# A change to a kernel

A Trainium2 kernel in raw Bass. Each change is traced through the code before it is run; then its result is given, and at the end why.

## The inputs

From the reference program:

~~~python
kernel_name = 'mk_xattn_seq_d2_seqx_r8_2ecdf2'
~~~

The reference program's inputs, by name, type and shape:

~~~text
x: float32 [64, 128, 128]
ctx_1024: float32 [64, 77, 128]
mask_Bx1xSxS2_ff0: float32 [64, 1, 128, 77]
mask_1x1xSxS2_ff0: float32 [1, 1, 128, 77]
mask_1xSxS2_bk1: bool [1, 128, 77]
L0_xattn_ln1_w: float32 [128]
L0_xattn_ln2_w: float32 [128]
L0_xattn_Wq: float32 [128, 1024]
L0_xattn_Wk: float32 [128, 256]
L0_xattn_Wv: float32 [128, 256]
L0_xattn_Wo: float32 [1024, 128]
L0_xattn_Wgate: float32 [128, 512]
L0_xattn_Wup: float32 [128, 512]
L0_xattn_Wdown: float32 [512, 128]
L1_xattn_position_encoding: float32 [1, 512, 128]
L1_xattn_content_bias: float32 [16, 64]
L1_xattn_position_bias: float32 [16, 64]
L1_xattn_segment_encoding: float32 [2, 16, 64]
L1_xattn_segment_bias: float32 [16, 64]
L1_xattn_Wq: float32 [128, 16, 64]
L1_xattn_Wk: float32 [128, 16, 64]
L1_xattn_Wv: float32 [128, 16, 64]
L1_xattn_Wr: float32 [128, 16, 64]
L1_xattn_Wo: float32 [128, 16, 64]
L1_xattn_ln1_gamma: float32 [128]
L1_xattn_ln1_beta: float32 [128]
L1_xattn_W1: float32 [128, 512]
L1_xattn_b1: float32 [512]
L1_xattn_W2: float32 [512, 128]
L1_xattn_b2: float32 [128]
L1_xattn_ln2_gamma: float32 [128]
L1_xattn_ln2_beta: float32 [128]
~~~

## The kernel

This version passes the check below. Parts that the changes do not touch are left out, as marked.

~~~python
from contextlib import ExitStack
import concourse.bass as bass
from concourse import mybir
F32 = mybir.dt.float32
U8 = mybir.dt.uint8
ALU = mybir.AluOpType
ACT = mybir.ActivationFunctionType
AX = mybir.AxisListType
B, S, C, H = 64, 128, 77, 128
NH, D = 16, 64
CC = NH // 2
GKV = 4
FF = 512
FC = FF // 128
J = S + C - 1
CW1 = C + 1
BANKS = [(0, 6), (6, 11), (11, 16)]
# ... lines 18 to 21 left out
EPS0, EPS1 = 1e-6, 1e-12
def at_least(eng, sem, value):
    if isinstance(value, int) and value <= 0:
        return
    eng.wait_ge(sem, value)
def upto_last(count):
    return min(count, B) if isinstance(count, int) else count
# ... lines 29 to 33 left out
        sp.nop(nofuse=True)
def by_pairs(eng, first, end, step):
    with eng.Fori(first // 2, end // 2) as half:
        for k in range(2):
            step(2 * half + (first % 2 + k), (first + k) % 2)
def active(b):
    return not isinstance(b, int) or 0 <= b < B
def steady_and_last(eng, step):
    for t in range(3):
        step(t, t % 2)
    by_pairs(eng, 3, B - 3, step)
    for t in range(B - 3, B + 2):
        step(t, t % 2)
def bcast_mid(ap, n):
    return ap.unsqueeze(1).to_broadcast([ap.shape[0], n, ap.shape[1]])
def bcast_last(ap, n):
    return ap.unsqueeze(2).to_broadcast([ap.shape[0], ap.shape[1], n])
def layer0(nc, d, x1T, ident, ps, halfneg):
    with ExitStack() as ctx:
        def sb(name, shape, dt=F32):
            return ctx.enter_context(nc.sbuf_tensor("l0_" + name, shape, dt))
# ... lines 55 to 58 left out
        wo = sb("wo", [128, CC, H])
# ... lines 60 to 64 left out
        XC = [sb(f"XC{p}", [128, 2, H]) for p in range(2)]
        XT = [sb(f"XT{p}", [128, S]) for p in range(2)]
        CT = [sb(f"CT{p}", [128, C]) for p in range(2)]
# ... lines 68 to 72 left out
        rstd = [sb(f"rstd{p}", [128, 2]) for p in range(2)]
# ... lines 74 to 76 left out
        VA = [sb(f"VA{p}", [C, GKV, D]) for p in range(2)]
# ... lines 78 to 82 left out
        P = sb("P", [128, NH, C])
        MX = sb("MX", [128, NH])
        PT = sb("PT", [C, NH, S])
        RS = sb("RS", [128, NH])
        AT = sb("AT", [128, CC, S])
# ... lines 88 to 96 left out
        HT = sb("HT", [128, FC, S])
# ... lines 98 to 107 left out
        s_ready, s_masked, s_max, s_centred, p_ready = (sem(n) for n in ("s_ready", "s_masked", "s_max", "s_centred", "p_ready"))
        pt_ready, pt_out = sem("pt_ready"), sem("pt_out")
        sum_ready, sum_inv, p_normed = sem("sum_ready"), sem("sum_inv"), sem("p_normed")
        pv_ready, at_out, wo_ready, xp_ready = sem("pv_ready"), sem("at_out"), sem("wo_ready"), sem("xp_ready")
# ... lines 112 to 117 left out
        def _(sp):
            def load(b, p):
                dma_after(sp, squared, b - 1)
                dma_after(sp, q_ready, 2 * (b - 1))
                dma_after(sp, kv_ready, b - 1)
                sp.dma_start(XC[p][:, 0, :], d["x"][b, :, :]).then_inc(x_in[p], 16)
                sp.dma_start(XC[p][0:C, 1, :], d["ctx"][b, :, :]).then_inc(x_in[p], 16)
                sp.dma_start(XT[p][:, :], d["xT"][b, :, :]).then_inc(x_in[p], 16)
                sp.dma_start(CT[p][:, :], d["ctxT"][:, b, :]).then_inc(x_in[p], 16)
# ... lines 127 to 154 left out
        def _(pe):
# ... lines 156 to 172 left out
            def weigh_values(m, p, k):
                pe.wait_ge(pt_out, 4 * m + 2 + 2 * k)
                for u in range(2):
                    g = 2 * k + u
                    mm = nc.tensor.matmul(ps[64 * u:64 * u + 64, 6 + k, :], VA[p][:, g, :],
                                          PT[:, 4 * g:4 * g + 4, :].rearrange("c n q -> c (n q)"), start=True, stop=True)
                mm.then_inc(pv_ready, 1)
# ... lines 180 to 191 left out
            def scores(f):
# ... lines 193 to 201 left out
            def project_out(m):
                pe.wait_ge(at_out, 2 * (m + 1))
                at_least(pe, hnt_out, m)
                for c in range(CC):
                    mm = nc.tensor.matmul(ps[:, 5, 0:H], AT[:, c, :], wo[:, c, :], start=(c == 0), stop=(c == CC - 1))
                mm.then_inc(wo_ready, 1)
            def transpose_normed(e):
                pe.wait_ge(hn_ready, e + 1)
                nc.tensor.transpose(ps[:, 5, 0:S], HN[:, :], ident[:, :]).then_inc(hnt_ready, 1)
# ... lines 211 to 217 left out
            def up(e):
                for k in range(FC):
                    mm = nc.tensor.matmul(ps[:, 4, k * S:(k + 1) * S], wgu[:, FF + k * 128:FF + (k + 1) * 128], HNT[:, :],
                                          start=True, stop=True)
                mm.then_inc(up_ready, 1)
            def down(e, p):
                pe.wait_ge(ht_ready, e + 1)
                for k in range(FC):
                    nc.tensor.matmul(ps[:, 3, 0:S], wd[:, k, :], HT[:, k, :], start=(k == 0), stop=False)
                nc.tensor.matmul(ps[:, 3, 0:S], XP[p][:, :], ident[:, :], start=False, stop=True).then_inc(down_ready, 1)
# ... lines 228 to 261 left out
        def _(act):
            def probs_evict(m):
                at_least(act, pv_ready, 2 * m)
                for g, bank in enumerate((6, 7, 0, 1)):
                    act.wait_ge(pt_ready, 4 * m + g + 1)
                    nc.scalar.copy(PT[:, 4 * g:4 * g + 4, :], ps[0:C, bank, :].rearrange("c (n q) -> c n q", n=4)).then_inc(pt_out, 1)
            def attn_evict(m):
                at_least(act, wo_ready, m)
                for k in range(2):
                    act.wait_ge(pv_ready, 2 * m + k + 1)
                    nc.scalar.copy(AT[:, 4 * k:4 * k + 4, :], ps[:, 6 + k, :].rearrange("c (n q) -> c n q", n=4)).then_inc(at_out, 1)
# ... lines 273 to 282 left out
            def normed_evict(e):
                act.wait_ge(hnt_ready, e + 1)
                at_least(act, up_ready, e)
                nc.scalar.copy(HNT[:, :], ps[:, 5, 0:S]).then_inc(hnt_out, 1)
# ... lines 287 to 290 left out
            def exps(f, k):
                act.wait_ge(s_centred, 2 * f + k + 1)
                nc.scalar.activation(P[:, 8 * k:8 * k + 8, :], P[:, 8 * k:8 * k + 8, :], ACT.Exp).then_inc(p_ready, 1)
# ... lines 294 to 333 left out
        def _(dve):
# ... lines 335 to 347 left out
            def normalise(f):
# ... lines 349 to 410 left out
            for p in range(2):
                last = nc.vector.memset(XC[p][:, :, :], 0.0)
# ... lines 413 to 423 left out
            nc.vector.tensor_scalar(wd[:, :, :], wd[:, :, :], 0.5, None, ALU.mult).then_inc(w_scaled, 1)
            steady_and_last(dve, step)
        @block.gpsimd
        def _(pool):
            def centre(f):
                for k in range(2):
                    pool.wait_ge(s_max, 2 * f + k + 1)
                    nc.gpsimd.tensor_tensor(P[:, 8 * k:8 * k + 8, :], P[:, 8 * k:8 * k + 8, :],
                                            bcast_last(MX[:, 8 * k:8 * k + 8], C), ALU.subtract).then_inc(s_centred, 1)
            def rope_cos(f):
                pool.wait_ge(q_out, 2 * (f + 1))
                at_least(pool, qt_ready, 2 * f)
                nc.gpsimd.tensor_tensor(QA[:, :, :], QE[:, :].rearrange("p (n d) -> p n d", d=D), bcast_mid(rope_q[:, 0:D], NH),
                                        ALU.mult).then_inc(q_cos, 1)
            def rope_sum(f):
                pool.wait_ge(q_cos, f + 1)
                pool.wait_ge(q_sin, f + 1)
                nc.gpsimd.tensor_tensor(QA[:, :, :], QA[:, :, :], QB[:, :, :], ALU.add).then_inc(q_roped, 1)
            def rope_keys(f):
# ... lines 443 to 451 left out
                nc.gpsimd.tensor_tensor(kb[:, :, h:], k[:, :, 0:h], bcast_mid(rope_k[:, D + h:], GKV), ALU.mult).then_inc(k_parts, 1)
                pool.wait_ge(k_parts, f + 1)
                nc.gpsimd.tensor_tensor(KA[:, :], KA[:, :], KB[:, :], ALU.add).then_inc(k_roped, 1)
            def rstd_x(f, p):
# ... lines 456 to 458 left out
                nc.gpsimd.tensor_tensor(rstd[p][:, :], ms[:, :], halfneg[:, 0:2], ALU.pow).then_inc(rstd_ready, 1)
# ... lines 460 to 480 left out
def prepare1(nc, d, t, ident, ones, ps):
    MT, GM, WT, U, DW, DC, ctxT = t["MT"], t["GM"], t["WT"], t["U"], t["DW"], t["DC"], t["ctxT"]
    with ExitStack() as ctx:
        def sb(name, shape, dt=F32):
            return ctx.enter_context(nc.sbuf_tensor("pr_" + name, shape, dt))
# ... lines 486 to 511 left out
        def _(pe):
# ... lines 513 to 527 left out
            pe.wait_ge(r_out, 2 * CC)
# ... lines 529 to 574 left out
        def _(dve):
            dve.wait_ge(w_in, 96)
            nc.vector.memset(U[:, :, :], 0.0).then_inc(dse_out, 0 + 1)
            nc.vector.tensor_tensor(dse[:, :], se1, se0, ALU.subtract).then_inc(small_out, 1)
            dve.wait_ge(small_out, 1)
            nc.vector.tensor_tensor(pr[:, 0, :], sbias, se0, ALU.mult)
            nc.vector.tensor_tensor(pr[:, 1, :], sbias, dse[:, :], ALU.mult).then_inc(small_out, 1)
            for c in range(CC):
                dve.wait_ge(r_ready, c + 1)
                nc.vector.tensor_scalar(rS[:, c, :], ps[:, c, 0:J], se0[:, c:c + 1], None, ALU.add).then_inc(rs_out, 1)
                nc.vector.tensor_copy(rT[:, c, :], ps[:, c, 0:J]).then_inc(r_out, 1)
            for c in range(CC):
                dve.wait_ge(r_out, c + 1)
                nc.vector.tensor_scalar(rT[:, c, :], rT[:, c, :], pb[:, c:c + 1], None, ALU.mult).then_inc(r_out, 1)
            s = 0
            for table in (GM, WT):
                for n in range(NH):
                    dve.wait_ge(step_ready, s + 1)
                    nc.vector.tensor_scalar(table[:, n, :], ps[:, s % 8, 0:J], SCALE, None, ALU.mult).then_inc(step_out, 1)
                    s += 1
            for g in range(4):
                dve.wait_ge(step_ready, s + 1)
                first = 8 * (g // 2) + g % 2
                nc.vector.tensor_scalar(MT[:, first:first + 7:2, :], ps[:, s % 8, :].rearrange("p (n h) -> p n h", n=4), SCALE, None,
                                        ALU.mult).then_inc(step_out, 1)
                s += 1
            for table in (cw, DW):
                for u in range(2):
                    dve.wait_ge(step_ready, s + 1)
                    nc.vector.tensor_scalar(table[:, u:NH:2], ps[:, s % 8, 0:CC], SCALE, None, ALU.mult).then_inc(step_out, 1)
                    s += 1
            for u in range(2):
                dve.wait_ge(step_ready, s + 1)
                nc.vector.tensor_scalar(bc[:, u:NH:2], ps[:, s % 8, 0:CC], SCALE, None, ALU.mult)
                nc.vector.tensor_scalar(DC[:, u:NH:2], ps[:, s % 8, CC:2 * CC], SCALE, None, ALU.mult).then_inc(step_out, 1)
                s += 1
            dve.wait_ge(step_out, s)
            nc.vector.tensor_tensor(WT[:, :, :], WT[:, :, :], bcast_last(bc[:, :], J), ALU.add).then_inc(consts, 1)
# ... lines 613 to 619 left out
def position_terms(nc, t, bd, x1T, ps):
    GM, WT, U = t["GM"], t["WT"], t["U"]
    with ExitStack() as ctx:
        def sb(name, shape, dt=F32):
            return ctx.enter_context(nc.sbuf_tensor("pt_" + name, shape, dt))
# ... lines 625 to 629 left out
        stored = [sem(f"stored{p}") for p in range(2)]
        block = ctx.enter_context(nc.Block())
        def loop(eng, step):
            step(0, 0)
            step(1, 1)
            by_pairs(eng, 2, S // 2, step)
        @block.scalar
        def _(act):
            def step(k, p):
                at_least(act, g_ready, 3 * (k - 1))
                nc.scalar.copy(xq[p][:, :, :], x1T[:, :, bass.ds(2 * k, 2)].rearrange("p b s -> p s b")).then_inc(xq_ready, 1)
            loop(act, step)
        @block.tensor
        def _(pe):
            def step(k, p):
                pe.wait_ge(xq_ready, k + 1)
                at_least(pe, w_added, 3 * (k - 1))
                for g, (a, z) in enumerate(BANKS):
                    nc.tensor.matmul(ps[:, 3 * p + g, 0:(z - a) * CW1], xq[p][:, :, :].rearrange("p s b -> p (s b)"),
                                     GM[:, a:z, bass.ds(S - 2 - 2 * k, CW1)], start=True, stop=True).then_inc(g_ready, 1)
            loop(pe, step)
        @block.vector
        def _(dve):
            def step(k, p):
                at_least(dve, stored[p], 16 * (k - p))
                for g, (a, z) in enumerate(BANKS):
                    dve.wait_ge(g_ready, 3 * k + g + 1)
                    nc.vector.tensor_tensor(ev[p][:, a:z, :], ps[:, 3 * p + g, 0:(z - a) * CW1].rearrange("p (n c) -> p n c", c=CW1),
                                            WT[:, a:z, bass.ds(S - 2 - 2 * k, CW1)], ALU.add).then_inc(w_added, 1)
            loop(dve, step)
        @block.gpsimd
        def _(pool):
            def step(k, p):
                pool.wait_ge(w_added, 3 * k + 3)
                nc.gpsimd.tensor_tensor(ev[p][:, :, :], ev[p][:, :, :], U[:, :, :], ALU.add).then_inc(u_added, 1)
            loop(pool, step)
        @block.sync
        def _(sp):
            def step(k, p):
                dma_after(sp, u_added, k + 1)
                for s in range(2):
                    sp.dma_start(bd[:, 2 * k + s, :], ev[p][64 * s:64 * s + 64, :, :].rearrange("b n c -> b (n c)")).then_inc(stored[p], 16)
            loop(sp, step)
            for p in range(2):
                sp.wait_ge(stored[p], 32 * (S // 4))
def layer1(nc, d, t, bd, out, x1T, ident, ps, halfneg):
    MT, DW, DC, ctxT = t["MT"], t["DW"], t["DC"], t["ctxT"]
    with ExitStack() as ctx:
        def sb(name, shape, dt=F32):
            return ctx.enter_context(nc.sbuf_tensor("l1_" + name, shape, dt))
        def sem(name):
            return ctx.enter_context(nc.semaphore("l1_" + name))
        wv = sb("wv", [128, NH * D])
        wo = sb("wo", [128, CC, H])
        w1 = sb("w1", [128, FF])
        w2 = sb("w2", [128, FC, H])
        b1 = sb("b1", [128, FC])
        rows = sb("rows", [128, 5, H])
        seg8 = sb("seg8", [128, C], U8)
        seg = sb("seg", [128, C])
        nm = sb("nm", [128, C])
        XT = [sb(f"XT{p}", [128, S]) for p in range(2)]
        CT = [sb(f"CT{p}", [128, C]) for p in range(2)]
        BD = [sb(f"BD{p}", [128, NH, CW1]) for p in range(2)]
        DS = sb("DS", [128, NH])
        T = sb("T", [128, NH, C])
        Z = sb("Z", [128, NH, 2, C])
        X1 = [sb(f"X1{p}", [128, H]) for p in range(2)]
        VA = [sb(f"VA{p}", [C, NH, D]) for p in range(2)]
        P = sb("P", [128, NH, C])
        MX = sb("MX", [128, NH])
        PT = sb("PT", [C, NH, S])
        RS = sb("RS", [128, NH])
        AT = sb("AT", [128, CC, S])
        Y = sb("Y", [128, 2, H])
        st = sb("st", [128, 2, 6])
        mv = sb("mv", [128, 2, 2])
        ve = sb("ve", [128, 2])
# ... lines 708 to 714 stand in the diff
        w_in = sem("w_in")
# ... lines 716 to 722 stand in the diff
        NW = 8
        block = ctx.enter_context(nc.Block())
        @block.sync
        def _(sp):
            def load(b, p):
                dma_after(sp, e["t_ready"], b - 1)
                v = bd[b, :, :].rearrange("(k s) e -> s k e", s=2)
                for s in range(2):
                    w = NH * CW1 - 1
                    sp.dma_start(BD[p][s:128:2, :, :].rearrange("q n c -> q (n c)")[:, 0:w], v[s, :, 1 - s:1 - s + w]).then_inc(bd_in[p], 16)
            load(0, 0)
            load(1, 1)
            for tile, n in ((wv, "wv1"), (w1, "w1"), (b1, "b1"), (seg8, "seg"), (nm, "cmask")):
                sp.dma_start(tile[:, :], d[n]).then_inc(w_in, 16)
# ... lines 737 to 766 stand in the diff
                    at_least(pe, e["s_added"], 3 * f)
                for k in range(3):
                    if part == 1:
                        pe.wait_ge(e["z_out"], 3 * f + k + 1)
                    a, z = Z_HEADS[3 * part + k]
                    for n in range(a, z):
                        w = 2 * C
# ... lines 774 to 817 stand in the diff
                else:
                    pe.wait_ge(e["s_added"], 3 * f)
# ... lines 820 to 878 stand in the diff
                if part == 0:
                    at_least(act, e["s_ready"], 3 * f)
                for k in range(3 * part, 3 * part + 3):
                    a, z = Z_HEADS[k]
                    act.wait_ge(e["z_ready"], 3 * f + k + 1)
# ... lines 884 to 898 stand in the diff
                for k in range(FC):
                    last = nc.scalar.activation(HT[:, k, :], ps[:, 6, k * S:(k + 1) * S], ACT.Relu, bias=b1[:, k:k + 1])
                last.then_inc(e["ht_out"], 1)
            def values_evict(f, p):
# ... lines 903 to 972 stand in the diff
                nc.vector.tensor_tensor(T[:, :, :], T[:, :, :], BD[p][:, :, 0:C], ALU.add).then_inc(e["t_ready"], 1)
            def add_max(f):
                at_least(dve, e["pt_ready"], 4 * f)
                at_least(dve, e["s_centred"], 3 * f)
                dve.wait_ge(e["t_ready"], f + 1)
                for k, (a, z) in enumerate(BANKS):
                    dve.wait_ge(e["s_ready"], 3 * f + k + 1)
                    nc.vector.tensor_tensor(P[:, a:z, :], ps[:, k, 0:(z - a) * C].rearrange("p (n c) -> p n c", c=C),
# ... lines 981 to 1048 stand in the diff
                    nc.gpsimd.tensor_tensor(P[:, a:z, :], P[:, a:z, :], bcast_last(MX[:, a:z], C), ALU.subtract) \
                        .then_inc(e["s_centred"], 1)
            def segments(f):
# ... lines 1052 to 1089 stand in the diff
            return ctx.enter_context(nc.sbuf_tensor(name, shape, dt))
        ps = ctx.enter_context(nc.psum_tensor("ps", [128, 8, BANK], F32))
        bd = nc.dram_tensor("bd_scratch", [B, S, NH * CW1], F32, kind="Internal").ap()
        ident = sb("ident", [128, 128])
        ones = sb("ones", [128, 128])
        halfneg = sb("halfneg", [128, 2])
        x1T = sb("x1T", [128, B, S])
        c_in = ctx.enter_context(nc.semaphore("c_in"))
        with nc.Block() as block:
            @block.sync
            def _(sp):
                sp.dma_start(ident[:, :], d["ident"]).then_inc(c_in, 16)
                sp.wait_ge(c_in, 16)
            @block.vector
            def _(dve):
                nc.vector.memset(ones[:, :], 1.0)
                nc.vector.memset(halfneg[:, :], -0.5)
        layer0(nc, d, x1T, ident, ps, halfneg)
        t = {"MT": sb("MT", [128, NH, H]), "DW": sb("DW", [128, NH]), "DC": sb("DC", [128, NH]), "ctxT": sb("ctxT", [128, B, C])}
        with nc.sbuf_tensor("GM", [128, NH, J], F32) as GM, nc.sbuf_tensor("WT", [128, NH, J], F32) as WT, \
                nc.sbuf_tensor("U", [128, NH, CW1], F32) as U:
            t.update(GM=GM, WT=WT, U=U)
            prepare1(nc, d, t, ident, ones, ps)
            position_terms(nc, t, bd, x1T, ps)
        layer1(nc, d, t, bd, out, x1T, ident, ps, halfneg)
def layouts(i):
# ... lines 1116 to 1124 left out
    d["mask"] = a["mask_Bx1xSxS2_ff0"].reshape(B, S, C)
    d["cmask"] = a["mask_1x1xSxS2_ff0"].reshape(S, C)
    d["seg"] = a["mask_1xSxS2_bk1"].reshape(S, C)
    d["wq0"] = a[L0 + "Wq"].reshape(H, NH, D)[:, order].reshape(H, NH * D)
    d["wkv0"] = np.concatenate([a[L0 + "Wk"], a[L0 + "Wv"]], axis=1)
    d["wo0"] = a[L0 + "Wo"].reshape(NH, D, H)[order].reshape(CC, 128, H).transpose(1, 0, 2)
    d["wgu"] = np.concatenate([a[L0 + "Wgate"], a[L0 + "Wup"]], axis=1)
    d["wd"] = a[L0 + "Wdown"].reshape(FC, 128, H).transpose(1, 0, 2)
    d["lns"] = np.stack([a[L0 + "ln1_w"], a[L0 + "ln2_w"]], axis=1)
    d["wqT"] = a[L1 + "Wq"].reshape(H, CC, 128).transpose(2, 1, 0)
    d["wkT"] = a[L1 + "Wk"].reshape(H, CC, 128).transpose(2, 1, 0)
    d["wr1"] = a[L1 + "Wr"].reshape(H, NH * D)
# ... lines 1137 to 1139 left out
    d["small"] = np.stack([s.reshape(CC, 128).T for s in small], axis=1)
    d["wv1"] = a[L1 + "Wv"].reshape(H, NH * D)
    d["wo1"] = a[L1 + "Wo"].reshape(H, CC, 128).transpose(2, 1, 0)
    d["w1"] = a[L1 + "W1"]
    d["w2"] = a[L1 + "W2"].reshape(FC, 128, H).transpose(1, 0, 2)
    d["b1"] = a[L1 + "b1"].reshape(FC, 128).T
    d["rows"] = np.stack([a[L1 + n] for n in ("ln1_gamma", "ln1_beta", "b2", "ln2_gamma", "ln2_beta")])
    inv = (1.0 / 10000.0 ** (np.arange(0, D, 2, dtype=np.float32) / np.float32(D))).astype(np.float32)
    ang = np.arange(S, dtype=np.float32)[:, None] * inv[None, :]
# ... lines 1149 to 1151 left out
    d["ident"] = np.eye(128, dtype=np.float32)
    return {k: np.ascontiguousarray(v) for k, v in d.items()}
def kernel(**inputs):
# ... lines 1155 to 1162 left out
    out = nc.dram_tensor("out_0_dram", (B, S, H), F32, kind="ExternalOutput").ap()
# ... lines 1164 to 1166 left out
~~~

## The check

Each version is built for the chip and then run in the instruction-level simulator with its race detector on. The run must end, and the outputs must be finite and agree with the reference within bounds. A version can fail by a data race, a semaphore race, a deadlock, NaN or inf, wrong values, a read of memory that it has not written, or a refusal by the build. The simulator fills memory that was never written with NaN and refuses most reads of bytes that still belong to an earlier tile.

## Change 1, to the kernel above

~~~diff
--- before.py
+++ after.py
@@ -708,7 +708,7 @@
         rs = sb("rs", [128, 2])
         NRM = sb("NRM", [128, 2, H])
         Z1 = sb("Z1", [128, H])
-        ZB = sb("ZB", [128, H])
+        ZB = [sb(f"ZB{p}", [128, H]) for p in range(2)]
         ZT = sb("ZT", [128, S])
         HT = sb("HT", [128, FC, S])
         OUT = [sb(f"OUT{p}", [128, H]) for p in range(2)]
@@ -716,7 +716,7 @@
         bd_in = [sem(f"bd_in{p}") for p in range(2)]
         stored = [sem(f"stored{p}") for p in range(2)]
         names = ("seg_ready xt_ready dd_ready ds_ready t_seg bd_masked t_ready z_ready z_out v_ready v_out s_ready s_added s_max "
-                 "s_centred p_ready pt_ready pt_out pt_out_v sum_ready sum_inv p_normed pv_ready at_out wo_ready "
+                 "s_centred p_ready pt_ready pt_out sum_ready sum_inv p_normed pv_ready at_out wo_ready "
                  "y_ready stat1 var1 rstd1 nrm1 z1_ready zb_ready zt_ready zt_out h_ready ht_out down_ready "
                  "w_ready stat2 var2 rstd2 nrm2 out_ready").split()
         e = {n: sem(n) for n in names}
@@ -737,30 +737,30 @@
             sp.dma_start(wo[:, :, :], d["wo1"]).then_inc(w_in, 16)
             sp.dma_start(w2[:, :, :], d["w2"]).then_inc(w_in, 16)
             sp.dma_start(rows[:, :, :], d["rows"].partition_broadcast(128)).then_inc(w_in, 16)
-            def step(b, p):
-                load(b, p)
-                store(b - 3, 1 - p)
             def store(b, p):
                 dma_after(sp, e["out_ready"], b + 1)
                 sp.dma_start(out[b, :, :], OUT[p][:, :]).then_inc(stored[p], 16)
-            load(2, 0)
-            by_pairs(sp, 3, B - 1, step)
-            step(B - 1, 1)
-            store(B - 3, 1)
-            store(B - 2, 0)
-            store(B - 1, 1)
+            def step(b, p):
+                load(b, p)
+                store(b - 5, 1 - p)
+            for b in range(2, 5):
+                load(b, b % 2)
+            step(5, 1)
+            by_pairs(sp, 6, B, step)
+            for b in range(B - 5, B):
+                store(b, b % 2)
             for p in range(2):
                 sp.wait_ge(stored[p], 16 * (B // 2))
         @block.tensor
         def _(pe):
-            def rows_and_segments(f, p, rows_of=True, more=True):
-                if rows_of:
-                    at_least(pe, e["pt_out_v"], f)
-                    at_least(pe, e["v_out"], 2 * f + 2)
-                    mm = nc.tensor.transpose(ps[:, 7, 128:256], XT[p][:, :], ident[:, :])
-                if more:
+            def rows_and_segments(f, p):
+                at_least(pe, e["zt_out"], f - 1)
+                at_least(pe, e["ds_ready"], f + 1)
+                if active(f):
+                    mm = nc.tensor.transpose(ps[:, 3, 128:256], XT[p][:, :], ident[:, :])
+                if active(f + 1):
                     pe.wait_ge(e["xt_ready"], f + 2)
-                    mm = nc.tensor.matmul(ps[:, 7, 0:NH], XT[1 - p][:, :], DW[:, :], start=True, stop=True)
+                    mm = nc.tensor.matmul(ps[:, 3, 0:NH], XT[1 - p][:, :], DW[:, :], start=True, stop=True)
                 mm.then_inc(e["dd_ready"], 1)
             def fold_context(f, part):
                 if part == 0:
@@ -774,44 +774,6 @@
                         mm = nc.tensor.matmul(ps[:, k, (n - a) * w:(n - a + 1) * w], MT[:, n, :],
                                               ctxT[:, bass.ds(f, 2), :].rearrange("p b c -> p (b c)"), start=True, stop=True)
                     mm.then_inc(e["z_ready"], 1)
-            def transpose_probs(m, groups):
-                if groups[0] == 0:
-                    at_least(pe, e["at_out"], 2 * m)
-                    at_least(pe, e["w_ready"], m - 1)
-                for g in groups:
-                    bank = (3, 4, 5, 7)[g]
-                    pe.wait_ge(e["p_normed"], 3 * m + min(g + 1, 3))
-                    if g >= 2:
-                        pe.wait_ge(e["v_out"], min(2 * m + g + 1, 2 * B) if isinstance(m, int) else 2 * m + g + 1)
-                    if g == 3:
-                        pe.wait_ge(e["ds_ready"], m + 2)
-                    for n in range(4 * g, 4 * g + 4):
-                        mm = nc.tensor.transpose(ps[0:C, bank, (n % 4) * S:(n % 4 + 1) * S], P[:, n, :], ident[:, :])
-                    mm.then_inc(e["pt_ready"], 1)
-            def transpose_normed(b):
-                pe.wait_ge(e["z1_ready"], b + 1)
-                nc.tensor.transpose(ps[:, 6, 0:S], Z1[:, :], ident[:, :]).then_inc(e["zt_ready"], 1)
-            def up(b):
-                pe.wait_ge(e["zt_out"], b + 1)
-                for k in range(FC):
-                    mm = nc.tensor.matmul(ps[:, 6, k * S:(k + 1) * S], w1[:, k * 128:(k + 1) * 128], ZT[:, :], start=True, stop=True)
-                mm.then_inc(e["h_ready"], 1)
-            def weigh_values(m, p, k):
-                pe.wait_ge(e["pt_out"], 3 * m + 2 + k)
-                if k == 1:
-                    pe.wait_ge(e["pt_out_v"], m + 1)
-                for c in range(4 * k, 4 * k + 4):
-                    for u in range(2):
-                        mm = nc.tensor.matmul(ps[64 * u:64 * u + 64, 3 + k, (c % 4) * S:(c % 4 + 1) * S], VA[p][:, 2 * c + u, :],
-                                              PT[:, 2 * c + u, :], start=True, stop=True)
-                mm.then_inc(e["pv_ready"], 1)
-            def values(f, p):
-                at_least(pe, e["w_ready"], f - 2)
-                at_least(pe, e["pt_out"], 3 * (f - 1))
-                pe.wait_ge(e["ds_ready"], f + 1)
-                for k, bank in enumerate((5, 7)):
-                    nc.tensor.matmul(ps[0:C, bank, :], CT[p][:, :], wv[:, k * 512:(k + 1) * 512], start=True, stop=True) \
-                        .then_inc(e["v_ready"], 1)
             def scores(f, p):
                 if p == 0:
                     pe.wait_ge(e["z_out"], 3 * f + 6)
@@ -820,59 +782,84 @@
                 for k, (a, z) in enumerate(BANKS):
                     nc.tensor.matmul(ps[:, k, 0:(z - a) * C], XT[p][:, :], Z[:, a:z, p, :],
                                      start=True, stop=True).then_inc(e["s_ready"], 1)
+            def values(f, p):
+                at_least(pe, e["at_out"], 2 * f)
+                for k in range(2):
+                    nc.tensor.matmul(ps[0:C, 4 + k, :], CT[p][:, :], wv[:, k * 512:(k + 1) * 512], start=True, stop=True) \
+                        .then_inc(e["v_ready"], 1)
+            def transpose_probs(m):
+                pe.wait_ge(e["ds_ready"], m + 2)
+                for g, bank in enumerate((3, 4, 5, 3)):
+                    pe.wait_ge(e["p_normed"], 3 * m + min(g + 1, 3))
+                    if g == 1:
+                        pe.wait_ge(e["v_out"], 2 * (m + 1))
+                    if g == 3:
+                        pe.wait_ge(e["pt_out"], 4 * m + 1)
+                    for n in range(4 * g, 4 * g + 4):
+                        mm = nc.tensor.transpose(ps[0:C, bank, (n % 4) * S:(n % 4 + 1) * S], P[:, n, :], ident[:, :])
+                    mm.then_inc(e["pt_ready"], 1)
+            def weigh_values(m, p, k):
+                pe.wait_ge(e["pt_out"], 4 * m + 2 + 2 * k)
+                for c in range(4 * k, 4 * k + 4):
+                    for u in range(2):
+                        mm = nc.tensor.matmul(ps[64 * u:64 * u + 64, 4 + k, (c % 4) * S:(c % 4 + 1) * S], VA[p][:, 2 * c + u, :],
+                                              PT[:, 2 * c + u, :], start=True, stop=True)
+                mm.then_inc(e["pv_ready"], 1)
+            def project_out(m):
+                pe.wait_ge(e["at_out"], 2 * (m + 1))
+                at_least(pe, e["w_ready"], m - 1)
+                for c in range(CC):
+                    mm = nc.tensor.matmul(ps[:, 7, 0:H], AT[:, c, :], wo[:, c, :], start=(c == 0), stop=(c == CC - 1))
+                mm.then_inc(e["wo_ready"], 1)
+            def transpose_normed(b):
+                pe.wait_ge(e["z1_ready"], b + 1)
+                nc.tensor.transpose(ps[:, 3, 0:S], Z1[:, :], ident[:, :]).then_inc(e["zt_ready"], 1)
+            def up(b):
+                pe.wait_ge(e["zt_out"], b + 1)
+                at_least(pe, e["ht_out"], b)
+                for k in range(FC):
+                    mm = nc.tensor.matmul(ps[:, 6, k * S:(k + 1) * S], w1[:, k * 128:(k + 1) * 128], ZT[:, :], start=True, stop=True)
+                mm.then_inc(e["h_ready"], 1)
             def down(b):
                 pe.wait_ge(e["ht_out"], b + 1)
-                at_least(pe, e["w_ready"], b)
+                pe.wait_ge(e["y_ready"], upto_last(b + 2))
                 for k in range(FC):
-                    mm = nc.tensor.matmul(ps[:, 5, 0:H], HT[:, k, :], w2[:, k, :], start=(k == 0), stop=(k == FC - 1))
+                    mm = nc.tensor.matmul(ps[:, 7, 0:H], HT[:, k, :], w2[:, k, :], start=(k == 0), stop=(k == FC - 1))
                 mm.then_inc(e["down_ready"], 1)
-            def project_out(m, p):
-                pe.wait_ge(e["at_out"], 2 * (m + 1))
-                for c in range(CC):
-                    mm = nc.tensor.matmul(ps[:, 6, 0:H], AT[:, c, :], wo[:, c, :], start=(c == 0), stop=(c == CC - 1))
-                mm.then_inc(e["wo_ready"], 1)
-            def step(t, p, front=True, mid=True, end=True, more=True):
-                if front:
+            def step(t, p):
+                if active(t):
+                    transpose_probs(t)
+                if p == 1 and active(t + 1):
+                    fold_context(t + 1, 1)
+                if active(t):
+                    weigh_values(t, p, 0)
+                    weigh_values(t, p, 1)
+                if active(t - 1):
+                    transpose_normed(t - 1)
+                if active(t - 2):
+                    down(t - 2)
+                if active(t + 1):
+                    scores(t + 1, 1 - p)
+                if active(t + 1) or active(t + 2):
+                    rows_and_segments(t + 1, 1 - p)
+                if active(t - 1):
+                    up(t - 1)
+                if active(t + 1):
                     values(t + 1, 1 - p)
-                    if p == 1:
-                        fold_context(t + 1, 0)
-                if mid:
-                    transpose_probs(t, (0, 1, 2))
-                if end:
-                    transpose_normed(t - 1)
-                if mid:
-                    transpose_probs(t, (3,))
-                if front and p == 1:
-                    fold_context(t + 1, 1)
-                if mid:
-                    weigh_values(t, p, 0)
-                if end:
-                    up(t - 1)
-                if mid:
-                    weigh_values(t, p, 1)
-                if front:
-                    scores(t + 1, 1 - p)
-                    rows_and_segments(t + 1, 1 - p, more=more)
-                if end:
-                    down(t - 1)
-                if mid:
-                    project_out(t, p)
+                if active(t):
+                    project_out(t)
+                if p == 0 and active(t + 2):
+                    fold_context(t + 2, 0)
             pe.wait_ge(w_in, 16 * NW)
-            rows_and_segments(-1, 1, rows_of=False)
-            step(-1, 1, mid=False, end=False)
-            step(0, 0, end=False)
-            step(1, 1)
-            step(2, 0)
-            by_pairs(pe, 3, B - 3, step)
-            step(B - 3, 1)
-            step(B - 2, 0, more=False)
-            step(B - 1, 1, front=False)
-            step(B, 0, front=False, mid=False)
+            for t in range(-3, 0):
+                step(t, t % 2)
+            steady_and_last(pe, step)
         @block.scalar
         def _(act):
             def fetch(f, p):
                 if not isinstance(f, int) or f >= 2:
                     act.wait_ge(e["dd_ready"], f)
+                    act.wait_ge(e["v_ready"], 2 * (f - 1))
                 nc.scalar.copy(XT[p][:, :], x1T[:, f, :])
                 nc.scalar.copy(CT[p][:, :], ctxT[:, f, :]).then_inc(e["xt_ready"], 1)
             def fold_evict(f, part):
@@ -884,15 +871,23 @@
                     nc.scalar.copy(Z[:, a:z, :, :].rearrange("p n b c -> p (n b c)"), ps[:, k % 3, 0:(z - a) * 2 * C]) \
                         .then_inc(e["z_out"], 1)
             def probs_evict(m):
-                for g, bank in enumerate((3, 4, 5)):
+                at_least(act, e["pv_ready"], 2 * m)
+                for g, bank in enumerate((3, 4, 5, 3)):
                     act.wait_ge(e["pt_ready"], 4 * m + g + 1)
-                    if g == 0:
-                        at_least(act, e["pv_ready"], 2 * m)
                     nc.scalar.copy(PT[:, 4 * g:4 * g + 4, :], ps[0:C, bank, :].rearrange("c (n q) -> c n q", n=4)).then_inc(e["pt_out"], 1)
+            def attn_evict(m):
+                at_least(act, e["wo_ready"], m)
+                for k in range(2):
+                    act.wait_ge(e["pv_ready"], 2 * m + k + 1)
+                    nc.scalar.copy(AT[:, 4 * k:4 * k + 4, :], ps[:, 4 + k, :].rearrange("c (n q) -> c n q", n=4)).then_inc(e["at_out"], 1)
             def normed_evict(b):
                 act.wait_ge(e["zt_ready"], b + 1)
                 at_least(act, e["h_ready"], b)
-                nc.scalar.copy(ZT[:, :], ps[:, 6, 0:S]).then_inc(e["zt_out"], 1)
+                nc.scalar.copy(ZT[:, :], ps[:, 3, 0:S]).then_inc(e["zt_out"], 1)
+            def exps(f):
+                for k, (a, z) in enumerate(BANKS):
+                    act.wait_ge(e["s_centred"], 3 * f + k + 1)
+                    nc.scalar.activation(P[:, a:z, :], P[:, a:z, :], ACT.Exp).then_inc(e["p_ready"], 1)
             def relu(b):
                 act.wait_ge(e["h_ready"], b + 1)
                 at_least(act, e["down_ready"], b)
@@ -903,70 +898,32 @@
                 at_least(act, e["pv_ready"], 2 * (f - 1))
                 for k in range(2):
                     act.wait_ge(e["v_ready"], 2 * f + k + 1)
-                    nc.scalar.copy(VA[p][:, 8 * k:8 * k + 8, :], ps[0:C, 5 + 2 * k, :].rearrange("c (n d) -> c n d", d=D)).then_inc(e["v_out"], 1)
-            def exps(f):
-                for k, (a, z) in enumerate(BANKS):
-                    act.wait_ge(e["s_centred"], 3 * f + k + 1)
-                    nc.scalar.activation(P[:, a:z, :], P[:, a:z, :], ACT.Exp).then_inc(e["p_ready"], 1)
-            def attn_evict(m):
-                at_least(act, e["wo_ready"], m)
-                for k in range(2):
-                    act.wait_ge(e["pv_ready"], 2 * m + k + 1)
-                    nc.scalar.copy(AT[:, 4 * k:4 * k + 4, :], ps[:, 3 + k, :].rearrange("c (n q) -> c n q", n=4)).then_inc(e["at_out"], 1)
-            def step(t, p, front=True, mid=True, end=True, more=True):
-                if front and more:
-                    fetch(t + 2, p)
-                if front:
+                    nc.scalar.copy(VA[p][:, 8 * k:8 * k + 8, :], ps[0:C, 4 + k, :].rearrange("c (n d) -> c n d", d=D)).then_inc(e["v_out"], 1)
+            def step(t, p):
+                if active(t):
+                    probs_evict(t)
+                if p == 1 and active(t + 1):
+                    fold_evict(t + 1, 1)
+                if active(t):
+                    attn_evict(t)
+                if active(t - 1):
+                    normed_evict(t - 1)
+                if active(t + 1):
+                    exps(t + 1)
+                if active(t - 1):
+                    relu(t - 1)
+                if active(t + 1):
                     values_evict(t + 1, 1 - p)
-                    if p == 1:
-                        fold_evict(t + 1, 0)
-                if mid:
-                    probs_evict(t)
-                if front and p == 1:
-                    fold_evict(t + 1, 1)
-                if end:
-                    normed_evict(t - 1)
-                    relu(t - 1)
-                if mid:
-                    attn_evict(t)
-                if front:
-                    exps(t + 1)
+                if active(t + 3):
+                    fetch(t + 3, 1 - p)
+                if p == 0 and active(t + 2):
+                    fold_evict(t + 2, 0)
             act.wait_ge(w_in, 16 * NW)
-            fetch(0, 0)
-            step(-1, 1, mid=False, end=False)
-            step(0, 0, end=False)
-            step(1, 1)
-            step(2, 0)
-            by_pairs(act, 3, B - 3, step)
-            step(B - 3, 1)
-            step(B - 2, 0, more=False)
-            step(B - 1, 1, front=False)
-            step(B, 0, front=False, mid=False)
+            for t in range(-3, 0):
+                step(t, t % 2)
+            steady_and_last(act, step)
         @block.vector
         def _(dve):
-            def rows_and_segments(f, p, rows_of=True, more=True):
-                dve.wait_ge(e["dd_ready"], f + 2)
-                if more:
-                    at_least(dve, e["t_seg"], f + 1)
-                    last = nc.vector.tensor_tensor(DS[:, :], ps[:, 7, 0:NH], DC[:, :], ALU.add)
-                if rows_of:
-                    at_least(dve, e["y_ready"], f - 1)
-                    last = nc.vector.tensor_copy(X1[p][:, :], ps[:, 7, 128:256])
-                last.then_inc(e["ds_ready"], 1)
-            def probs_evict(m):
-                dve.wait_ge(e["pt_ready"], 4 * (m + 1))
-                at_least(dve, e["pv_ready"], 2 * m)
-                nc.vector.tensor_copy(PT[:, 12:16, :], ps[0:C, 7, :].rearrange("c (n q) -> c n q", n=4)).then_inc(e["pt_out_v"], 1)
-            def normalise(f):
-                for k, (a, z) in enumerate(BANKS):
-                    dve.wait_ge(e["p_ready"], 3 * f + k + 1)
-                    at_least(dve, e["p_normed"], 3 * f)
-                    nc.vector.tensor_reduce(RS[:, a:z], P[:, a:z, :], AX.X, ALU.add).then_inc(e["sum_ready"], 1)
-                    dve.wait_ge(e["sum_ready"], 3 * f + k + 1)
-                    nc.vector.reciprocal(RS[:, a:z], RS[:, a:z]).then_inc(e["sum_inv"], 1)
-                    dve.wait_ge(e["sum_inv"], 3 * f + k + 1)
-                    nc.vector.tensor_tensor(P[:, a:z, :], P[:, a:z, :], bcast_last(RS[:, a:z], C), ALU.mult) \
-                        .then_inc(e["p_normed"], 1)
             def add_positions(f, p):
                 dve.wait_ge(e["t_seg"], f + 1)
                 dve.wait_ge(e["bd_masked"], f + 1)
@@ -981,68 +938,83 @@
                                             T[:, a:z, :], ALU.add).then_inc(e["s_added"], 1)
                     dve.wait_ge(e["s_added"], 3 * f + k + 1)
                     nc.vector.tensor_reduce(MX[:, a:z], P[:, a:z, :], AX.X, ALU.max).then_inc(e["s_max"], 1)
-            def layer_norm(k, b, source_ready, outp, done, scale_row, shift_row):
-                stat, var, rstd, nrm = (e[n + str(k + 1)] for n in ("stat", "var", "rstd", "nrm"))
-                dve.wait_ge(source_ready, b + 1)
-                at_least(dve, stat, 2 * b)
-                nc.vector.bn_stats(st[:, k, :], Y[:, k, :]).then_inc(stat, 1)
-                dve.wait_ge(stat, 2 * b + 1)
-                dve.nop(nofuse=True)
-                nc.vector.bn_aggr(mv[:, k, :], st[:, k, :]).then_inc(stat, 1)
-                dve.wait_ge(stat, 2 * b + 2)
-                nc.vector.tensor_scalar(ve[:, k:k + 1], mv[:, k, 1:2], EPS1, None, ALU.add).then_inc(var, 1)
-                nc.vector.scalar_tensor_tensor(NRM[:, k, :], Y[:, k, :], mv[:, k, 0:1], rows[:, scale_row, :],
-                                               ALU.subtract, ALU.mult).then_inc(nrm, 1)
-                dve.wait_ge(nrm, b + 1)
-                dve.wait_ge(rstd, b + 1)
-                nc.vector.scalar_tensor_tensor(outp, NRM[:, k, :], rs[:, k:k + 1], rows[:, shift_row, :],
-                                               ALU.mult, ALU.add).then_inc(done, 1)
-            def norm1(m, p):
-                dve.wait_ge(e["wo_ready"], m + 1)
-                nc.vector.tensor_tensor(Y[:, 0, :], ps[:, 6, 0:H], X1[p][:, :], ALU.add).then_inc(e["y_ready"], 1)
-                at_least(dve, e["zt_ready"], m)
-                at_least(dve, e["zb_ready"], m)
-                layer_norm(0, m, e["y_ready"], Z1[:, :], e["z1_ready"], 0, 1)
-            def mlp_residual(b):
+            def rows_and_segments(f, p):
+                dve.wait_ge(e["dd_ready"], f + 2)
+                if active(f + 1):
+                    at_least(dve, e["t_seg"], f + 1)
+                    last = nc.vector.tensor_tensor(DS[:, :], ps[:, 3, 0:NH], DC[:, :], ALU.add)
+                if active(f):
+                    at_least(dve, e["y_ready"], f - 1)
+                    last = nc.vector.tensor_copy(X1[p][:, :], ps[:, 3, 128:256])
+                last.then_inc(e["ds_ready"], 1)
+            def normalise(f):
+                for k, (a, z) in enumerate(BANKS):
+                    dve.wait_ge(e["p_ready"], 3 * f + k + 1)
+                    at_least(dve, e["p_normed"], 3 * f)
+                    nc.vector.tensor_reduce(RS[:, a:z], P[:, a:z, :], AX.X, ALU.add).then_inc(e["sum_ready"], 1)
+                    dve.wait_ge(e["sum_ready"], 3 * f + k + 1)
+                    nc.vector.reciprocal(RS[:, a:z], RS[:, a:z]).then_inc(e["sum_inv"], 1)
+                    dve.wait_ge(e["sum_inv"], 3 * f + k + 1)
+                    nc.vector.tensor_tensor(P[:, a:z, :], P[:, a:z, :], bcast_last(RS[:, a:z], C), ALU.mult) \
+                        .then_inc(e["p_normed"], 1)
+            def mlp_residual(b, p):
                 dve.wait_ge(e["down_ready"], b + 1)
                 dve.wait_ge(e["zb_ready"], b + 1)
-                nc.vector.tensor_tensor(Y[:, 1, :], ps[:, 5, 0:H], ZB[:, :], ALU.add).then_inc(e["w_ready"], 1)
-            def norm2(b, p):
-                at_least(dve, stored[p], 8 * (b - p))
-                layer_norm(1, b, e["w_ready"], OUT[p][:, :], e["out_ready"], 3, 4)
-            def step(t, p, front=True, mid=True, end=True, more=True):
-                if mid:
-                    probs_evict(t)
-                if front:
-                    add_positions(t + 1, 1 - p)
+                nc.vector.tensor_tensor(Y[:, 1, :], ps[:, 7, 0:H], ZB[p][:, :], ALU.add).then_inc(e["w_ready"], 1)
+            def attn_residual(m, p):
+                dve.wait_ge(e["wo_ready"], m + 1)
+                nc.vector.tensor_tensor(Y[:, 0, :], ps[:, 7, 0:H], X1[p][:, :], ALU.add).then_inc(e["y_ready"], 1)
+            def norms(m, p):
+                which = [(k, b) for k, b in ((0, m), (1, m - 2)) if active(b)]
+                stat, var, rstd, nrm = ([e[f"{n}{k + 1}"] for k in range(2)] for n in ("stat", "var", "rstd", "nrm"))
+                for k, b in which:
+                    dve.wait_ge((e["y_ready"], e["w_ready"])[k], b + 1)
+                    at_least(dve, stat[k], 2 * b)
+                    nc.vector.bn_stats(st[:, k, :], Y[:, k, :]).then_inc(stat[k], 1)
+                for k, b in which:
+                    dve.wait_ge(stat[k], 2 * b + 1)
+                    dve.nop(nofuse=True)
+                    nc.vector.bn_aggr(mv[:, k, :], st[:, k, :]).then_inc(stat[k], 1)
+                for k, b in which:
+                    dve.wait_ge(stat[k], 2 * b + 2)
+                    nc.vector.tensor_scalar(ve[:, k:k + 1], mv[:, k, 1:2], EPS1, None, ALU.add).then_inc(var[k], 1)
+                for k, b in which:
+                    nc.vector.scalar_tensor_tensor(NRM[:, k, :], Y[:, k, :], mv[:, k, 0:1], rows[:, 3 * k, :],
+                                                   ALU.subtract, ALU.mult).then_inc(nrm[k], 1)
+                for k, b in which:
+                    if k == 0:
+                        at_least(dve, e["zt_ready"], b)
+                        at_least(dve, e["zb_ready"], b)
+                        to, done = Z1, e["z1_ready"]
+                    else:
+                        at_least(dve, stored[p], 8 * (b - p))
+                        to, done = OUT[p], e["out_ready"]
+                    dve.wait_ge(nrm[k], b + 1)
+                    dve.wait_ge(rstd[k], b + 1)
+                    nc.vector.scalar_tensor_tensor(to[:, :], NRM[:, k, :], rs[:, k:k + 1], rows[:, 3 * k + 1, :],
+                                                   ALU.mult, ALU.add).then_inc(done, 1)
+            def step(t, p):
+                if active(t + 1):
                     add_max(t + 1)
-                if end:
-                    mlp_residual(t - 1)
-                if front:
-                    rows_and_segments(t + 1, 1 - p, more=more)
+                if active(t - 2):
+                    mlp_residual(t - 2, p)
+                if active(t + 1) or active(t + 2):
+                    rows_and_segments(t + 1, 1 - p)
+                if active(t + 1):
                     normalise(t + 1)
-                if mid:
-                    norm1(t, p)
-                if end:
-                    norm2(t - 1, 1 - p)
+                if active(t):
+                    attn_residual(t, p)
+                norms(t, p)
+                if active(t + 2):
+                    add_positions(t + 2, p)
             dve.wait_ge(w_in, 16 * NW)
             nc.vector.tensor_copy(seg[:, :], seg8[:, :])
             nc.vector.tensor_scalar(nm[:, :], nm[:, :], -1e30, None, ALU.mult).then_inc(e["seg_ready"], 1)
-            rows_and_segments(-1, 1, rows_of=False)
-            step(-1, 1, mid=False, end=False)
-            step(0, 0, end=False)
-            step(1, 1)
-            step(2, 0)
-            by_pairs(dve, 3, B - 3, step)
-            step(B - 3, 1)
-            step(B - 2, 0, more=False)
-            step(B - 1, 1, front=False)
-            step(B, 0, front=False, mid=False)
+            for t in range(-3, 0):
+                step(t, t % 2)
+            steady_and_last(dve, step)
         @block.gpsimd
         def _(pool):
-            def masked_positions(f, p):
-                pool.wait_ge(bd_in[p], 16 * (f - p) + 32)
-                nc.gpsimd.tensor_tensor(BD[p][:, :, 0:C], BD[p][:, :, 0:C], bcast_mid(nm[:, :], NH), ALU.add).then_inc(e["bd_masked"], 1)
             def centre(f):
                 for k, (a, z) in enumerate(BANKS):
                     pool.wait_ge(e["s_max"], 3 * f + k + 1)
@@ -1052,38 +1024,34 @@
                 pool.wait_ge(e["ds_ready"], f + 1)
                 at_least(pool, e["s_added"], 3 * f)
                 nc.gpsimd.tensor_tensor(T[:, :, :], bcast_mid(seg[:, :], NH), bcast_last(DS[:, :], C), ALU.mult).then_inc(e["t_seg"], 1)
+            def masked_positions(f, p):
+                pool.wait_ge(bd_in[p], 16 * (f - p) + 32)
+                nc.gpsimd.tensor_tensor(BD[p][:, :, 0:C], BD[p][:, :, 0:C], bcast_mid(nm[:, :], NH), ALU.add).then_inc(e["bd_masked"], 1)
             def rstd(k, b):
                 pool.wait_ge(e[f"var{k + 1}"], b + 1)
                 nc.gpsimd.tensor_tensor(rs[:, k:k + 1], ve[:, k:k + 1], halfneg[:, 0:1], ALU.pow).then_inc(e[f"rstd{k + 1}"], 1)
-            def residual_bias(m):
+            def residual_bias(m, p):
                 pool.wait_ge(e["z1_ready"], m + 1)
-                at_least(pool, e["w_ready"], m)
-                nc.gpsimd.tensor_tensor(ZB[:, :], Z1[:, :], rows[:, 2, :], ALU.add).then_inc(e["zb_ready"], 1)
-            def step(t, p, front=True, mid=True, end=True, more=True):
-                if front:
+                at_least(pool, e["w_ready"], m - 1)
+                nc.gpsimd.tensor_tensor(ZB[p][:, :], Z1[:, :], rows[:, 2, :], ALU.add).then_inc(e["zb_ready"], 1)
+            def step(t, p):
+                if active(t + 1):
                     centre(t + 1)
-                if mid:
+                if active(t + 2):
+                    segments(t + 2)
+                if active(t):
                     rstd(0, t)
-                if end:
-                    rstd(1, t - 1)
-                if mid:
-                    residual_bias(t)
-                if front and more:
-                    masked_positions(t + 2, p)
-                    segments(t + 2)
+                if active(t - 2):
+                    rstd(1, t - 2)
+                if active(t):
+                    residual_bias(t, p)
+                if active(t + 3):
+                    masked_positions(t + 3, 1 - p)
             pool.wait_ge(w_in, 16 * NW)
             pool.wait_ge(e["seg_ready"], 1)
-            masked_positions(0, 0)
-            segments(0)
-            step(-1, 1, mid=False, end=False)
-            step(0, 0, end=False)
-            step(1, 1)
-            step(2, 0)
-            by_pairs(pool, 3, B - 3, step)
-            step(B - 3, 1)
-            step(B - 2, 0, more=False)
-            step(B - 1, 1, front=False)
-            step(B, 0, front=False, mid=False)
+            for t in range(-3, 0):
+                step(t, t % 2)
+            steady_and_last(pool, step)
 def build(nc, d, out):
     with ExitStack() as ctx:
         def sb(name, shape, dt=F32):
~~~

### Trace

1. The diff, hunk by hunk.
 - Buffers: `ZB` becomes two tiles `ZB0`, `ZB1`.
 - Semaphores: `pt_out_v` goes.
 - sync: loads run further ahead; `store(b - 5, 1 - p)`; the loop is `by_pairs(sp, 6, B, step)`.
 - tensor: rows and segments move from bank 7 to bank 3, values to 4 and 5, probs to 3, 4, 5, 3, weighted values to 4 and 5, `project_out` from 6 to 7, `down` from 5 to 7, the normed transpose from 6 to 3. `down` now runs for `t - 2`, and its `at_least(pe, e["w_ready"], b)` goes.
 - scalar: four probs evictions; `fetch(t + 3)` adds a `v_ready` wait.
 - vector: `norms` interleaves norm 1 of m with norm 2 of m-2; `add_positions(t + 2)` closes the step.
 - gpsimd: the order and lags change; `residual_bias` writes `ZB[p]`.
 - All four compute engines run t = -3..-1, then `steady_and_last`.

2. Trip counts. `by_pairs(eng, 3, 61)` runs half = 1..29, so t = 3..60; the tail is 61..65. On sync, half = 3..31 gives b = 6..63 with stores 1..58; `step(5, 1)` stores 0 and the last loop stores 59..63. Each batch is stored once, and the parity of b-5 is 1-p. Closed.

3. Does the sync order block? `load(6)` needs `t_ready` 5, from `add_positions(4)` in vector step 2; `store(0)` before it needs `out_ready` 1, also step 2 and earlier, in `norms`. `add_positions(6)` is in step 4. OUT of batch b waits for `8 * (b - p)`, the store of b-2, which sits behind `load(b + 3)` and so needs vector step b-1; norm 2 of b is in step b+2. No cycle.

4. Prologue. At t = -3 scalar does `fetch(0, 0)` and gpsimd masks 0. At t = -2 tensor does `rows_and_segments(-1, 1)`: `xt_ready` 1, one matmul, `dd_ready` 1; vector writes DS, `ds_ready` 1; gpsimd `segments(0)`; vector `add_positions(0)`. At t = -1 come the second fold, `scores(0)`, `rows_and_segments(0, 0)` (`dd_ready` 2) and `values(0)`. `fetch(2, 0)` waits for `dd_ready` 2 and `v_ready` 2. `scores(0)` reads XT0 ahead of that transpose, and the Trainium skill's TensorE page has matmuls complete in program order, so XT0 and CT0 are free. Closed.

5. Bank 3, middle trip t = 10. Probs group 0 waits for `ds_ready` 12 (`rows_and_segments(10)` evicted). Group 3 waits for `pt_out` 41, group 0's eviction. `weigh_values(10, 0, 1)` waits for `pt_out` 44, so `transpose_normed(9)` finds the bank empty. `rows_and_segments(11)` waits for `zt_out` 10, batch 9 evicted, and for `ds_ready` 12. At t = 64 no rows step stands between normed 62 and 63, but `up(62)` at t = 63 waited for `zt_out` 63. Closed.

6. Banks 4 and 5. Group 1 waits for `v_out` 2(m+1), so both value banks are evicted. `weigh_values` waits for `pt_out` 4m+2 and 4m+4, covering groups 1 and 2. `values(t + 1)` waits for `at_out` 2(t+1), both evictions of t. VA[p] is covered by `v_out` for its reader, and `values_evict(f)` waits for `pv_ready` 2(f-1). Bank 6: `up(b)` waits for `ht_out` b. Closed.

7. Banks 0 to 2 and Z. At even t, `fold_context(t + 2, 0)` waits for `s_added` 3(t+2), the scores of t+1 read out. Part 1 waits for `z_out` 3f+k+1 per bank; even scores wait for 3f+6 and odd ones for `s_added` 3f. The order on scalar matches. No block.

8. Vector and gpsimd tiles. `ZB[p]` of m waits for `w_ready` m-1, meaning mlp residual m-2 has read it; its reader waits for `zb_ready` b+1. X1[p] of f waits for `y_ready` f-1. DS waits for `t_seg` f+1; T waits for `s_added` 3f. In `norms`, every `stat` wait at 2b+2 comes before the NRM pass, and `rstd` is waited on before `rs` is read. `segments(t + 2)` precedes `rstd(0, t)` on gpsimd, matching vector, where rows come before norms. The steady cycle closes: `down(t - 2)` needs `ht_out` t-1 and `y_ready` t, both from step t-1.

9. Bank 7, middle trip. At step 11 tensor runs `down(9)` and then `project_out(11)`, which waits for `w_ready` 10, so `down(9)` has been read. At step 12 `down(10)` waits for `y_ready` 12, so `project_out(11)` has been read. Each down in the middle trips is protected from the previous down through the projection that stands between them.

10. Bank 7, the tail: does that projection still exist? Step 63: `down(61)`, `project_out(63)`. Step 64: `down(62)` with `y_ready` `upto_last(64)` = 64; `active(64)` is false, so there is no `project_out(64)`. Step 65: `down(63)` waits for `ht_out` 64 and `y_ready` `upto_last(65)` = 64, already met at step 64. Bank 7 now holds the sum of batch 62, which vector step 64 reads with `nc.vector.tensor_tensor(Y[:, 1, :], ps[:, 7, 0:H], ZB[p][:, :], ALU.add)`, raising `w_ready` to 63.

11. Could `ht_out` 64 imply that read? It comes from `relu(63)`, which waits for `h_ready` 64 and `down_ready` 63. `h_ready` 64 is `up(63)`, needing `zt_out` 64 and `ht_out` 63. `zt_out` 64 is `normed_evict(63)`, from `zt_ready` 64, from `z1_ready` 64, a vector increment of step 63. `down_ready` 63 says only that the matmuls of batch 62 have written. None follows the step 64 read.

12. Other tensor waits between the two downs: at step 64 only those of `transpose_normed(63)`, before `down(62)`, and `up(63)`; at step 65 none besides `down(63)`'s own. The waiters on `w_ready` are `project_out`, `residual_bias` (last value 62) and `norms` on vector itself. None of them passes 63 to tensor. The removed `at_least(pe, e["w_ready"], b)` would have named exactly 63 for b = 63.

13. So `down(63)` writes `ps[:, 7, 0:H]`, the same bank, partitions and columns that vector reads for batch 62, with no ordering. The Trainium skill's PSUM page says that a TensorE write and a VectorE read in one bank and quadrant collide and are not arbitrated by the hardware. By time the read will usually be over: `up(63)` and the four `ACT.Relu` activations come in between. The values may therefore come out right, but a detector of unordered accesses sees a write after an unsynchronised read.

14. Weighing. The prologue, the steady trips and the sync queue close without a cycle; no stale semaphore name or unwritten tile was found, and the growth of ZB is 512 bytes per partition. The one fault is the tail of bank 7 at step 65, a missing order on every schedule, though an actual overlap is only possible. The forecast is a data race between `down(63)` and the mlp residual of batch 62.

Verdict before the run: it fails with a data race (chance of passing: 10 in 100).

### Result

The version failed with a data race.

~~~text
PsumBankConflict: PSUM bank conflict (core 0): PE WRITE(ps) and the earlier DVE READ(ps) both use PSUM bank 7, partitions 0-31, and nothing orders them: the earlier instruction is DVE instruction #3599 and engine PE is only synchronized with DVE instructions through #3597.
Prior Instruction I-4946 : DVE TensorTensor wait:S[l1_zb_ready]>=63 out=[dt.float32@l1_Y_set+128:[[256, 128], [1, 128]]] in=[dt.float32@ps_set+3584:[[4096, 128], [1, 128]], dt.float32@l1_ZB0_set:[[128, 128], [1, 128]]] op=AluOpType.add  update:S[l1_w_ready]++1
Current Instruction I-3839 :  PE Matmult wait:S[l1_y_ready]>=64 out=[dt.float32@ps_set+3584:[[4096, 128], [1, 128]]] in=[dt.float32@l1_w2_set:[[512, 128], [1, 128]], dt.float32@l1_HT_set:[[512, 128], [1, 128]]] start_tensor_calc=True stop_tensor_calc=False tile_size=(128, 128) tile_position=(0, 0) 
~~~

## Trying a fix

Steps 9 to 13 found it: DVE #3599, the batch 62 read waiting for `l1_zb_ready` 63, stays unordered with `down(63)`; PE, synchronized only through #3597, waits for `l1_y_ready` 64. Its first matmul starts bank 7 again. Restoring the removed `w_ready` wait supplies that order.

~~~diff
--- before.py
+++ after.py
@@ -824,4 +824,5 @@
                 pe.wait_ge(e["ht_out"], b + 1)
                 pe.wait_ge(e["y_ready"], upto_last(b + 2))
+                at_least(pe, e["w_ready"], b)
                 for k in range(FC):
                     mm = nc.tensor.matmul(ps[:, 7, 0:H], HT[:, k, :], w2[:, k, :], start=(k == 0), stop=(k == FC - 1))
~~~

For `down(63)` the wait asks for `w_ready` 63, raised by the batch 62 read itself. That read needs only `down(62)` and `zb_ready` 63, so no cycle arises. In steady trips `project_out(b + 1)` has already waited for the same count. The next increment needs this `down`, so the wait is not overtaken. No buffer grows. The remaining risk is a second fault hidden behind the first, but banks 3 to 6 appear covered in the tail. Chance of passing: 90 in 100.

The patched version passed the check.

The pass confirms the restored order under the checker; the patched version was not run on a chip. The patch cures the fault: for every b from 1 to 62 `project_out(b + 1)` had already waited for that count, so only `down(63)` gains order, giving up its overlap with the read. "That read needs only `down(62)` and `zb_ready` 63" leaves out the vector queue: `norms(63, 1)` of step 63 comes first.

## Why change 1 failed

The deciding rule comes from the Trainium skill's PSUM page: TensorE and VectorE on one bank and quadrant need ordering. Before the change `down` itself waited for `w_ready` b, whatever trip followed. An overlap on a chip would corrupt data or raise an error. Whether one happens was not run; `up(63)` and four activations probably let the read finish first.

The trace in hindsight. Steps 10 to 12 decided it: the missing `project_out(64)`, the capped wait met twice at 64, and the walk back from `ht_out` 64 without reaching `w_ready` 63. Step 12 named the value that the repair restores.

The pass of the patched version settles the open doubts under this checker: the queue order of step 3, the prologue and banks 0 to 6. Step 3 rested on `dma_after`, whose body is largely left out.

To carry over. When a change drops a direct wait because another instruction between two writers of a PSUM bank carries the order, check the drained last trips, where that instruction is no longer issued and a capped wait such as `upto_last` repeats a value already met.
